# A change to a kernel

A Trainium2 kernel in raw Bass. Each change is traced through the code before it is run; then its result is given, and at the end why.

## The inputs

From the reference program:

~~~python
kernel_name = 'mk_recurrent_d1_jaxref_r4_9cc255'
~~~

The reference program's inputs, by name, type and shape:

~~~text
L0_attn_u: float32 [8, 1024, 256]
L0_attn_D: float32 [256]
L0_attn_Lambda_re: float32 [64]
L0_attn_Lambda_im: float32 [64]
L0_attn_log_dt: float32 [256]
L0_attn_W_re: float32 [256, 64]
L0_attn_W_im: float32 [256, 64]
L0_ffn_w_gate: float32 [704, 256]
L0_ffn_w_up: float32 [704, 256]
L0_ffn_w_down: float32 [256, 704]
~~~

## The kernel

This version passes the check below. Parts that the changes do not touch are left out, as marked.

~~~python
from contextlib import ExitStack
import numpy as np
import concourse.bass as bass
from concourse import mybir
F32 = mybir.dt.float32
F16 = mybir.dt.float16
BF16 = mybir.dt.bfloat16
U32 = mybir.dt.uint32
I32 = mybir.dt.int32
ALU = mybir.AluOpType
ACT = mybir.ActivationFunctionType
AX_X = mybir.AxisListType.X
AX_XY = mybir.AxisListType.XY
P = 128
SEQS, LSEQ, H = 8, 1024, 256
NT = SEQS * LSEQ // P
NP = NT // 2
BPS = LSEQ // P
TAPS = 128
NS = 64
I = 704
BLK = 16
NB = I // BLK
XB = H // BLK
KT = H // P
NC = 2 * (NB + XB)
RT = (I + P - 1) // P
NC11 = 2 * I // P
JO, JI = 8, 2
FH, FA = 4, 8
C2 = 2
NQ = H // C2
G8 = 8
EPS = 1e-5
TINY = 1e-12
SHRINK = 1.0 + 2.0 ** -22
XS = 2.0 ** 11
CS = 2.0 ** 8
MAGIC = 1.5 * 2.0 ** 23
SQ = 0.15625 * 2.0 ** 22
C0 = 1.375 * 2.0 ** 22
EXPONENT = 0x7F800000
EXP1 = 2.0 ** 23
PARTS = ((0, NQ // 2), (NQ // 2, NQ // 4 * 3), (NQ // 4 * 3, NQ))
class Steps:
    def __init__(self, eng, sem):
        self.eng, self.sem, self.n = eng, sem, 0
    def mark(self, ins):
        ins.then_inc(self.sem, 1)
        self.n = self.n + 1
        return ins
    def settle(self, upto=None):
        self.eng.wait_ge(self.sem, self.n if upto is None else upto)
def after(eng, sem, value):
    if not isinstance(value, int) or value > 0:
        eng.wait_ge(sem, value)
def build(nc, u, u_rev, D, Lre, Lim, logdt, Wre, Wim, wg, wu, wd, out):
    kpad = nc.dram_tensor("kpad", (H, 2, 3 * P), F16)
# ... lines 59 to 61 left out
    with ExitStack() as ctx:
        ctx.enter_context(nc.allow_non_contiguous_dma(reason="a small load of D"))
        def sb(name, shape, dt):
            return ctx.enter_context(nc.sbuf_tensor(name, shape, dt))
        def sem(name):
            return ctx.enter_context(nc.semaphore(name))
# ... lines 68 to 79 left out
        def carve(words):
            used[0] += words
            assert used[0] <= 14336
            return work[:, used[0] - words:used[0]]
# ... lines 84 to 88 left out
        LATE = used[0]
# ... lines 90 to 94 left out
        xhl = [xhl_words[:, 2 * H * i:2 * H * (i + 1)].bitcast(F16).rearrange("p (t c) -> p t c", t=2) for i in range(2)]
        xT_words = carve(4 * H)
        xT = [xT_words[:, 2 * H * i:2 * H * (i + 1)].bitcast(F16).rearrange("p (t c k) -> p t c k", t=2, c=4) for i in range(2)]
# ... lines 98 to 101 left out
        def small(words):
            su[0] += words
            assert su[0] <= 864
            return sm[:, su[0] - words:su[0]]
        HB, XH = slice(0, 2 * NB), slice(2 * NB, NC)
# ... lines 107 to 113 left out
        ps = ctx.enter_context(nc.psum_tensor("ps", [P, 4096], F32))
# ... lines 115 to 124 left out
        def by_two(tiles):
            return tiles.rearrange("p t (q c) -> p t q c", c=C2)
        def x_part(part, g):
            return xh[:, :, part, bass.ds(g * 4, 4), :].rearrange("p q t c -> p t q c")
# ... lines 129 to 149 left out
        k_free = sem("k_free")
        k_pad = sem("k_pad")
        k_zero = sem("k_zero")
        k_split = sem("k_split")
        k_dram = sem("k_dram")
        w_blk = sem("w_blk")
        k_max = sem("k_max")
# ... lines 157 to 170 left out
        w_tr = sem("w_tr")
        w_ca = sem("w_ca")
        con_ok = sem("con_ok")
        v_ok = sem("v_ok")
        q_ok = sem("q_ok")
        rn_ok = sem("rn_ok")
        nm_ok = sem("nm_ok")
        fl_ok = sem("fl_ok")
        ln_ok = sem("ln_ok")
        fl_in = sem("fl_in")
        k_am = sem("k_am")
        k_sc = sem("k_sc")
        a_xs = sem("a_xs")
        a_hi = sem("a_hi")
        a_lp = sem("a_lp")
        x_in = [sem(f"x_in{i}") for i in range(2)]
        x_n = sem("x_n")
        x_r = sem("x_r")
        x_hl = sem("x_hl")
        x_tp = sem("x_tp")
        x_tc = sem("x_tc")
        t_in = [sem(f"t_in{i}") for i in range(2)]
        cv_h = sem("cv_h")
        cv_e = sem("cv_e")
        gu_p = sem("gu_p")
        sg_a = sem("sg_a")
        h_v = sem("h_v")
        v_v = sem("v_v")
        sq_a = sem("sq_a")
        p2_v = sem("p2_v")
        gs_a = sem("gs_a")
        b6_v = sem("b6_v")
        tb_p = sem("tb_p")
        hl_v = sem("hl_v")
        hT_p = sem("hT_p")
        hT_a = sem("hT_a")
        dn_p = sem("dn_p")
        g_a = sem("g_a")
        o_in = sem("o_in")
        f_p = sem("f_p")
# ... lines 211 to 215 left out
        RW = RT * H
        WW = 2 * RW + 2 * I
        scr, late = [0], [LATE - 1024]
        def scratch(words):
            scr[0] += words
            assert scr[0] <= LATE - 1024
            return work[:, scr[0] - words:scr[0]]
        def lasting(words):
            late[0] += words
            assert late[0] <= LATE
            return work[:, late[0] - words:late[0]]
# ... lines 227 to 263 left out
        W_MATS = ((0, nbk), (nbk, 2 * nbk), (2 * nbk, WW // BLK))
        W_COLS = (slice(0, RW), slice(RW, 2 * RW), slice(2 * RW, WW))
# ... lines 266 to 272 left out
        def by_block(words, b0, b1):
            sc = wrs[:, b0:b1].rearrange("p (b k) -> p b k", k=1).to_broadcast([P, b1 - b0, BLK])
            return words.rearrange("p (b k) -> p b k", k=BLK), sc
        def part_of(cols, out, part, width, scale):
            q = r_f16[:, cols, :].rearrange("p (t b) k -> p t (b k)", b=width // BLK)
            o = out[:, :, part * width:(part + 1) * width]
            sc = scale[:, cols, :].rearrange("p c (o i) -> p c o i", o=1)
            return q, o, sc.to_broadcast([P, cols.stop - cols.start, JO, JI])
        def columns(x, ch):
            return slice(0 if ch else 2 * NB, NC if x else 2 * NB)
        def pieces(x, ch):
            c = columns(x, ch)
            if not ch:
                return [c]
            middle = NC // 2 if x else NB
            return [slice(0, middle), slice(middle, c.stop)]
        def pieces_before(it):
            return 2 * it + 1 if not isinstance(it, int) or it > 0 else it + 2
        C_GATE, C_FLOOR, C_DOWN, C_CONV, C_ROUND = range(5)
        w_out = []
        for n in range(8):
            mat, part, k = n // 4, n // 2 % 2, n % 2
            b = 512 * (n if n < 5 else n - 5)
            w_out.append((ps[:, b:b + I // 2].bitcast(F16), wgu[:, part, k, mat * I:mat * I + I]))
        DOWN_BANK = [512 * b for b in (4, 5, 6, 4, 5)]
        for n in range(5):
            dst, c0, chunks = (wdh, 4 * n, NC11) if n < 3 else (wdl, 4 * (n - 3), RT)
            c = min(4, chunks - c0)
            w_out.append((ps[:, DOWN_BANK[n]:DOWN_BANK[n] + 128 * c].bitcast(F16).rearrange("p (c h) -> p c h", h=H),
                          dst[:, c0:c0 + c, :]))
        block = ctx.enter_context(nc.Block())
        NF = NT // 4
        S_CONV = NP // 4
        PAIRS = (H // G8) // 3
        S_TAIL = S_CONV + 2 * PAIRS
        def groups_before(it):
            return min((it - S_CONV) // 2 * 3 + (it - S_CONV) % 2 * 2, H // G8) if it > S_CONV else 0
        def groups_of(it):
            return groups_before(it + 1) - groups_before(it)
        PEEL = 4
        TURNS = (2, 3, 0, 1)
        FIRST = NT // 4 - 2
        OPEN = (19, 24)
        LAST = ((NT - 8, NT - 6), (NT - 6, NT - 4), (NT - 4, NT - 2), (NT - 2, NT - 1), (NT - 1, NT))
        CLOSING = {S_TAIL: ((12, 0), (12, 1), (0, 2), (1, 2), (2, 2), (3, 2)),
                   S_TAIL + 1: ((4, 2), (5, 2), (6, 2), (7, 2)),
                   S_TAIL + 2: ((8, 2), (9, 2), (10, 2), (11, 2), (13, 0)),
                   S_TAIL + 3: ((12, 2), (13, 1), (13, 2))}
        @block.sync
        def _(sp):
            def load_x(p, par):
                after(sp, x_r, p - 1)
                sp.dma_start(xin[1 - par], u_t[:, bass.ds(p * 2, 2), :]).then_inc(x_in[par], 16)
            sp.dma_start(dt, bass.AP(logdt.tensor, logdt.offset, [[0, P], [1, H]])).then_inc(s_small, 16)
            for m, w in enumerate((Lre, Lim)):
                dst = (lre, lim)[m]
                for half in range(2):
                    sp.dma_start(dst[64 * half:64 * half + 64, :], w.rearrange("(n o) -> n o", o=1)).then_inc(s_small, 16)
            for m, w in enumerate((Wre, Wim)):
                for half in range(2):
                    sp.dma_start(wn[:, m, :, 64 * half:64 * half + 64],
                                 w.rearrange("(t p) n -> p t n", p=P)).then_inc(s_wn, 16)
            sp.wait_ge(s_const, 2)
            sp.dma_start(dk[0:P:FA, :], D.rearrange("(o g) -> o g", g=16)).then_inc(s_d, 16)
            for m, w in enumerate((wg, wu)):
                base = wraw[:, m * RW:(m + 1) * RW].rearrange("p (t k) -> p t k", k=H)
                sp.dma_start(base[:, 0:RT - 1, :], w[0:(RT - 1) * P, :].rearrange("(t p) k -> p t k", p=P)).then_inc(s_w, 16)
                sp.dma_start(base[0:I - (RT - 1) * P, RT - 1, :], w[(RT - 1) * P:I, :]).then_inc(s_w, 16)
            sp.dma_start(wraw[:, 2 * RW:].rearrange("p (t i) -> p t i", t=2),
                         wd.rearrange("(t p) i -> p t i", p=P)).then_inc(s_w, 16)
            for i in range(4):
                sp.dma_start(gbuf[:, 16 * i:16 * i + 16, :], urev[:, 16 * i:16 * i + 16, :]).then_inc(s_xa[i], 16)
            for p in range(2):
                load_x(p, p)
            sp.wait_ge(k_zero, 1)
            for lo in (0, 2 * P - 1):
                w = P - 1 if lo == 0 else P
                sp.dma_start(kpad.ap()[:, :, lo:lo + w].rearrange("(p a) b i -> p (a b) i", p=P),
                             zero.bitcast(F16).rearrange("p (r i) -> p r i", i=P)[:, :, 0:w]).then_inc(k_pad, 16)
            load_x(2, 0)
            def store_filter():
                sp.wait_ge(k_split, 3)
                for part, src in enumerate((kh, kl)):
                    for a in range(8):
                        sp.dma_start(
                            bass.AP(kpad, part * 3 * P + P - 1 + 16 * a, [[16 * 6 * P, 16], [6 * P, 16], [1, 16]]),
                            src[a:P:FA, :].rearrange("p (g b) -> p g b", b=16)).then_inc(k_dram, 16)
            def load_t(n, par):
                after(sp, cv_h, n - 1)
                sp.dma_start(tpl[par], bass.AP(kpad, n * (4 * 6 * P), [[1, P], [3 * P, 8], [1, 2 * P]])
                             ).then_inc(t_in[par], 16)
            def copy_input(i):
                if i < SEQS - 1:
                    sp.dma_start(out[i:i + 1], u[i:i + 1]).then_inc(o_in, 16)
            for it in range(PEEL):
                load_x(it + 3, (it + 1) % 2)
                if it == 2:
                    store_filter()
                copy_input(it)
            for it in range(PEEL, S_CONV):
                load_x(it + 3, (it + 1) % 2)
                copy_input(it)
            sp.wait_ge(k_pad, 32)
            sp.wait_ge(k_dram, 16 * 16)
            sp.wait_ge(w_ca, 13)
            load_t(0, 0)
            sp.wait_ge(x_hl, 2 * S_CONV + 4)
            load_t(1, 1)
            with sp.Fori(0, PAIRS - 1) as q:
                for par in range(2):
                    load_x(q * 2 + (S_CONV + par + 3), 1 - par)
                    for k in range(4 - 2 * par):
                        load_t(q * 6 + (4 * par + k + 2), k % 2)
            for it in range(S_TAIL - 2, NP - 3):
                load_x(it + 3, (it + 1) % 2)
                for n in range(2 * groups_before(it) + 2, min(2 * groups_before(it + 1) + 2, H // 4)):
                    load_t(n, n % 2)
            for n in range(2 * groups_before(NP - 3) + 2, H // 4):
                load_t(n, n % 2)
            sp.wait_ge(cv_h, H // 4)
            sp.dma_start(u_last, u_t[:, NT - 8:NT, :]).then_inc(u_in, 16)
            for n, (t0, t1) in enumerate(LAST):
                sp.wait_ge(f_t, n + 1)
                sp.dma_start(out_t[:, t0:t1, :], gbuf[:, t0:t1, :]).then_inc(f_st, 16)
            sp.wait_ge(f_st, 16 * len(LAST))
        @block.gpsimd
        def _(pool):
            own = Steps(pool, pool_n)
            nc.gpsimd.memset(dk, 0.0).then_inc(s_const, 1)
            for t in (id16[:], id32):
                own.mark(nc.gpsimd.memset(t, 0.0))
                own.settle()
                own.mark(nc.gpsimd.affine_select(out=t, in_=t, compare_op=ALU.not_equal, fill=1.0, base=0,
                                                 pattern=[[-1, P]], channel_multiplier=1))
            own.mark(nc.gpsimd.memset(flip, 0.0))
            own.settle()
            own.mark(nc.gpsimd.affine_select(out=flip, in_=flip, compare_op=ALU.not_equal, fill=1.0, base=1 - P,
# ... lines 410 to 412 left out
            def tables(it, x, ch):
                cols = columns(x, ch)
                pool.wait_ge(b6_v, it + 1)
                after(pool, hl_v, it - 1)
                pool.wait_ge(x_hl, it * 2 + 4 if x else 2 * NP)
                if ch:
                    after(pool, p2_v, it - 1)
                    own.mark(nc.gpsimd.tensor_scalar(ei.bitcast(I32), mt.bitcast(I32), 1.0 / EXP1, None, ALU.mult))
                if x:
                    own.mark(nc.gpsimd.tensor_scalar(s_[:, XH], b6[:, XH], XS, None, ALU.mult))
                if ch:
                    own.settle()
# ... lines 425 to 435 left out
                if ch:
                    after(pool, gs_a, it - 1)
                    nc.gpsimd.tensor_scalar(p2.bitcast(I32), ei.bitcast(I32), EXP1, None, ALU.mult).then_inc(p2_v, 1)
            def a_low(g):
                pool.wait_ge(a_hi, g + 1)
                nc.gpsimd.tensor_tensor(x_part(1, g), by_two(gbuf[:, 4 * g:4 * g + 4, :]), x_part(0, g), ALU.subtract
                                        ).then_inc(a_lp, 1)
            def gated(n, part):
                q0, q1 = PARTS[part]
                pool.wait_ge(g_a, n * 4 + 4)
                pool.wait_ge(cv_e, q1 * C2 // G8)
                gc = by_two(gbuf[:, 4 * n:4 * n + 4, :])[:, :, q0:q1, :]
                yc = yv[:, q0:q1, 4 * n:4 * n + 4, :].rearrange("p q t c -> p t q c")
                nc.gpsimd.tensor_tensor(gc, gc, yc, ALU.mult).then_inc(f_p, 1)
            def add_out(t0, t1):
                nc.gpsimd.dma_start(out_t[:, t0:t1, :], gbuf[:, t0:t1, :], accum_op=ALU.add).then_inc(f_out, 16)
# ... lines 452 to 474 left out
            def some_gated(it):
                room = 4
                ready = [(n, part) for n, part in todo if 4 * n + 3 <= it * 2 - 5 and it >= OPEN[part]]
                for n, part in sorted(ready, key=lambda job: (job[1], job[0])):
                    room -= 2 if part == 0 else 1
                    if room < 0:
                        break
                    gated(n, part)
                    todo.remove((n, part))
                    made[0] += 1
            def closing_gated(it):
                assert not todo
                for n, part in CLOSING[it]:
                    gated(n, part)
                    made[0] += 1
                    if part == 2 and n % 2:
                        stores.append(n // 2 * 8)
            def some_stores():
                if stores:
                    pool.wait_ge(f_p, made[0])
                    if sent[0] == 0:
                        pool.wait_ge(o_in, 16 * (SEQS - 1))
                for t0 in stores:
                    add_out(t0, t0 + 8)
                    sent[0] += 1
                stores.clear()
            for it in range(NP + 1):
                tables(it, it < NP - 2, it >= 1)
                some_stores()
                if it < NP - 2:
                    pool.wait_ge(x_hl, 2 * (it + 3))
                elif it < NP:
                    pool.wait_ge(hl_v, it)
                if it < S_CONV:
                    a_low(it * 2)
                    a_low(it * 2 + 1)
                if OPEN[0] <= it < S_TAIL:
                    some_gated(it)
                elif S_TAIL <= it < NP:
                    closing_gated(it)
                    if it == NP - 1:
# ... lines 516 to 519 left out
        def _(act):
            def a_scale(g):
                for t in range(4):
                    tile = gbuf[:, bass.ds(g * 4 + t, 1), :].rearrange("p o h -> p (o h)")
                    ins = nc.scalar.activation(tile, tile, ACT.Identity, scale=rs_c[:, bass.ds(g * 4 + t, 1)],
                                               bias=nm_c[:, bass.ds(g * 4 + t, 1)])
                ins.then_inc(a_xs, 1)
            def a_high(g, count):
                act.wait_ge(a_xs, count)
                if isinstance(g, int) and g == 0:
                    act.wait_ge(k_max, 1)
                    act.wait_ge(w_ca, 13)
                nc.scalar.activation(x_part(0, g), by_two(gbuf[:, bass.ds(g * 4, 4), :]), ACT.Copy).then_inc(a_hi, 1)
            def x_norm(p, par):
                act.wait_ge(x_in[par], (p - par) * 8 + 16)
                for t in range(2):
                    tile = xin[1 - par][:, t, :]
                    ins = nc.scalar.activation(tile, tile, ACT.Identity, scale=rstd[:, bass.ds(p * 2 + t, 1)],
                                               bias=nmr[:, bass.ds(p * 2 + t, 1)])
                ins.then_inc(x_n, 1)
            def x_copy(p, par):
                act.wait_ge(x_tp, p + 1)
                after(act, gu_p, p * 2 - 2)
                nc.scalar.copy(xT[par], p_xT).then_inc(x_tc, 1)
            def h_copy(n, par, src=p_hT):
                act.wait_ge(hT_p, n + 1)
                after(act, dn_p, n - 1)
                nc.scalar.copy(hT[par], src).then_inc(hT_a, 1)
            def silu_gate(m):
                act.wait_ge(gu_p, m + 1)
                after(act, h_v, m)
                nc.scalar.activation(sg, p_gu[:, 0:I], ACT.Silu, scale=con[:, C_GATE:C_GATE + 1]).then_inc(sg_a, 1)
            def silu_out(n, t, par, src=None):
                act.wait_ge(dn_p, n + 1)
                nc.scalar.activation(gbuf[:, bass.ds(n, 1), :].rearrange("p o h -> p (o h)"),
                                     p_dn[:, t, :] if src is None else src, ACT.Silu,
                                     scale=gsc[par][:, t:t + 1]).then_inc(g_a, 1)
            def square(it, pp, x, ch, n):
                if n == 0:
                    after(act, hl_v, it - 1)
                    after(act, x_hl, it * 2 + 4 if x else 2 * NP)
                c = pieces(x, ch)[n]
                act.wait_ge(v_v, pieces_before(it) + (n + 1))
                nc.scalar.activation(d_bf[:, c], by_blk[pp][:, c], ACT.Square,
                                     scale=float(SQ ** 0.5)).then_inc(sq_a, 1)
            def down_scale(p, par):
                act.wait_ge(p2_v, p + 1)
                after(act, g_a, p * 2 - 2)
                nc.scalar.activation(gsc[par], p2, ACT.Copy, scale=con[:, C_DOWN:C_DOWN + 1]).then_inc(gs_a, 1)
            def y_copy(c8):
                act.wait_ge(cv_h, c8 * 2 + 2)
                nc.scalar.activation(yv[:, bass.ds(c8 * 4, 4), :, :].rearrange("p q t c -> p q c t"),
                                     p_cv.rearrange("p (q c) t -> p q c t", c=C2), ACT.Copy,
                                     scale=con[:, C_CONV:C_CONV + 1]).then_inc(cv_e, 1)
            def step(it, par, x, xt, xn, gu, ch, td, a2=False, cv=0, c0=None, td1=True, first=True, more=None):
                if td:
                    h_copy(it * 2 - 4, 0)
                if a2 and first:
                    a_scale(it * 2)
                if gu and first:
                    silu_gate(it * 2)
                square(it, 1 - par, x, ch, 0)
                if ch:
                    square(it, 1 - par, x, ch, 1)
                if td and td1:
                    if a2:
                        after(act, a_lp, it)
                    silu_out(it * 2 - 5, 1, 1 - par)
                if xt:
                    x_copy(it + 1, 1 - par)
                if cv:
                    y_copy(c0)
                if xn:
                    x_norm(it + 3, 1 - par)
                if a2:
                    scaled = it + 7 if isinstance(it, int) and it < 2 else it + (NT // 8 + 1)
                    if not first:
                        a_high(it * 2, scaled)
                if more is not None:
                    a_scale(more)
                if gu:
                    silu_gate(it * 2 + 1)
                if td:
                    h_copy(it * 2 - 3, 1)
                if a2:
                    if first:
                        a_high(it * 2, scaled)
                    a_high(it * 2 + 1, scaled)
                if td:
                    if a2:
                        act.wait_ge(a_lp, it)
                    silu_out(it * 2 - 4, 0, par)
                if ch:
                    down_scale(it - 1, 1 - par)
                if cv == 2:
                    y_copy(c0 + 1)
            act.wait_ge(s_small, 16 * 5)
            nc.scalar.activation(dt, dt, ACT.Exp).then_inc(k_exp, 1)
# ... lines 618 to 655 left out
            def weights_out(ns):
                for n in ns:
                    act.wait_ge(w_tr, n + 1)
                    src, dst = w_out[n]
                    nc.scalar.copy(dst, src).then_inc(w_ca, 1)
            def high(m):
                act.wait_ge(w_g, m + 1)
                nc.scalar.copy(gu_hi[m], wraw[:, W_COLS[m]]).then_inc(w_h, 1)
            high(0)
            act.wait_ge(k_pad, 32)
            x_norm(1, 1)
            a_scale(7)
            high(1)
            weights_out(range(0, 6))
            square(-2, 1, True, False, 0)
            weights_out(range(6, 8))
            a_scale(9)
            x_copy(0, 0)
            a_scale(11)
            act.wait_ge(w_g, 3)
            for k in range(2):
                nc.scalar.copy(dn_hi[k], dn_src).then_inc(w_h, 1)
            a_scale(0)
            square(-1, 0, True, False, 0)
            weights_out(range(8, 11))
            x_norm(2, 0)
            act.wait_ge(w_lo, 3)
            silu_gate(0)
            weights_out(range(11, 13))
            x_copy(1, 1)
            act.wait_ge(k_sc, 1)
            nc.scalar.activation(kt, kt, ACT.Copy, scale=mxs).then_inc(k_split, 1)
            act.wait_ge(k_split, 1)
            nc.scalar.copy(kh, kt).then_inc(k_split, 1)
            for it in range(PEEL):
                step(it, it % 2, True, it >= 1, True, True, it >= 1, it >= 2, a2=True, td1=it >= 3, first=it >= 1,
                     more=13 if it == 1 else None)
                if it == 1:
                    a_scale(15)
            with act.Fori(0, (S_CONV - PEEL) // 2) as q:
                for par in range(2):
                    step(q * 2 + (PEEL + par), par, True, True, True, True, True, True, a2=True)
            act.wait_ge(con_ok, 1)
            with act.Fori(0, PAIRS) as q:
                for par in range(2):
                    step(q * 2 + (S_CONV + par), par, True, True, True, True, True, True, cv=2 - par, c0=q * 3 + 2 * par)
            for it in range(S_TAIL, NP - 2):
                step(it, it % 2, True, True, it < NP - 3, True, True, True, cv=groups_of(it), c0=groups_before(it))
            step(NP - 2, 0, False, True, False, True, True, True)
            step(NP - 1, 1, False, False, False, True, True, True)
            h_copy(NT - 4, 0)
            silu_out(NT - 5, 1, 1)
            square(NP, 1, False, True, 0)
            h_copy(NT - 3, 1)
            square(NP, 1, False, True, 1)
            silu_out(NT - 4, 0, 0)
            silu_out(NT - 3, 1, 0, p_dn2)
            down_scale(NP - 1, 1)
            for t in range(2):
                h_copy(NT - 2 + t, t, (p_hT, p_hT2)[t])
            for t in range(2):
                silu_out(NT - 2 + t, t, 1, (None, p_dn2)[t])
        @block.vector
        def _(dve):
            own = Steps(dve, dve_n)
            V = nc.vector
            def scales(it, pp, x, ch):
                cols = columns(x, ch)
# ... lines 724 to 729 left out
                own.settle()
                floor = fl_p if ch else fl
                own.mark(V.scalar_tensor_tensor(s_[:, cols], bm[:, cols], SHRINK / 6.0, floor[:, cols], ALU.mult, ALU.max))
                own.settle()
                own.mark(V.reciprocal(rs[:, cols], s_[:, cols]))
            def scales_and_largest(it, pp, x, ch):
# ... lines 736 to 744 left out
                if ch:
                    own.mark(ins)
                    own.settle()
                    V.tensor_reduce(mt, b6[:, HB].rearrange("p (t b) -> p t b", t=2), AX_X, ALU.max).then_inc(b6_v, 1)
                else:
                    ins.then_inc(b6_v, 1)
                    dve.wait_ge(b6_v, it + 1)
                own.mark(V.reciprocal(rs_p[:, cols], b6[:, cols]))
            def inverse(pp, x, ch, rs=rs):
                own.settle()
                for c in pieces(x, ch):
                    v = by_blk[pp][:, c]
                    sc = rs[:, c].rearrange("p (c k) -> p c k", k=1).to_broadcast([P, c.stop - c.start, BLK])
                    V.tensor_tensor(v, v, sc, ALU.mult).then_inc(v_v, 1)
            def twice(cols):
                return s_[:, cols].rearrange("p (c i) -> p c i", i=1).to_broadcast([P, cols.stop - cols.start, JI])
            def scale_hi(cols):
                own.settle()
                own.mark(V.tensor_scalar(shi[:, cols, :], twice(cols), XS, None, ALU.mult))
                own.settle()
            def scale_lo(cols):
                own.mark(V.scalar_tensor_tensor(slo[:, cols, :], twice(cols), XS, shi[:, cols, :], ALU.mult, ALU.subtract))
            def round_a(it, pp, n, c):
                dve.wait_ge(sq_a, pieces_before(it) + (n + 1))
                v = by_blk[pp][:, c]
                own.mark(V.scalar_tensor_tensor(v, d_bf[:, c], C0, v, ALU.add, ALU.subtract))
            def round_b(pp, c, seen):
                own.settle(seen)
                return V.scalar_tensor_tensor(r_f16[:, c], d_bf[:, c], C0, by_blk[pp][:, c], ALU.add, ALU.subtract)
            def x_parts(p, par):
                dve.wait_ge(x_r, p + 1)
                after(dve, x_tp, p - 1)
                for part, scale in enumerate((shi, slo)):
                    q, o, sc = part_of(XH, xhl[par], part, H, scale)
                    V.tensor_tensor(o, q, sc, ALU.mult).then_inc(x_hl, 1)
            def x_first(p):
                scales(p - 2, 1 - p, True, False)
                inverse(1 - p, True, False)
            def x_second(p):
                scale_hi(XH)
                scale_lo(XH)
                round_a(p - 2, 1 - p, 0, XH)
                round_b(1 - p, XH, own.n).then_inc(x_r, 1)
                own.settle()
            def h_mult(m, t, par):
                dve.wait_ge(sg_a, m + 1)
                V.tensor_tensor(vb[par][:, I * t:I * t + I], sg, p_gu[:, I:2 * I], ALU.mult).then_inc(h_v, 1)
            def h_parts(p, par, only=(0, 1)):
                own.settle()
                after(dve, hT_p, p * 2 - 2)
                t0, t1 = only[0], only[-1] + 1
                for part, scale in enumerate((shi, slo)):
                    q, o, sc = part_of(slice(NB * t0, NB * t1), hilo[par][:, t0:t1], part, I, scale)
                    ins = V.tensor_tensor(o, q, sc, ALU.mult)
                    own.mark(ins) if part == 0 else ins.then_inc(hl_v, 1)
            own.mark(V.memset(fl[:, XH], TINY))
            own.mark(V.memset(fl[:, HB], 0.0))
# ... lines 802 to 840 left out
            for m, (a, b) in enumerate(W_MATS):
                ins = V.tensor_reduce(mxi[:, m:m + 1], wbm[:, a:b], AX_X, ALU.max)
                own.mark(ins) if m < 2 else ins.then_inc(w_max, 1)
            def statistics(i):
                dve.wait_ge(s_xa[i], 16)
                for t in range(NT // 4 * i, NT // 4 * (i + 1)):
                    own.mark(V.bn_stats(stt[:, t * 6:t * 6 + 6], gbuf[:, t, :]))
            def largest_of_rows(made, n, done):
                dve.wait_ge(made, 1)
                own.mark(V.tensor_reduce(mrow[0:n, 0:1], p_row[0:n, :], AX_X, ALU.max))
                own.settle()
                V.tensor_copy(row[0:n, :], mrow[0:n, 0:1].to_broadcast([n, P])).then_inc(done, 1)
# ... lines 853 to 860 left out
            own.settle()
            own.mark(V.tensor_scalar(mean, mean, 0.5, None, ALU.mult))
            own.mark(V.scalar_tensor_tensor(rq, rq, 0.25, rq, ALU.mult, ALU.mult))
            own.mark(V.tensor_scalar(va, va, 1.0 / H, EPS, ALU.mult, ALU.add))
            own.settle()
            V.tensor_tensor(va, va, rq, ALU.add).then_inc(v_ok, 1)
            def powers(cols):
                own.mark(V.tensor_scalar(mxo[:, cols], p_all[:, cols], 1e-30, None, ALU.max))
                own.settle()
                own.mark(V.tensor_scalar(mp2[:, cols].bitcast(U32), mxo[:, cols].bitcast(U32), EXPONENT, None,
                                         ALU.bitwise_and))
                own.settle()
                own.mark(V.reciprocal(minv[:, cols], mp2[:, cols]))
# ... lines 874 to 900 left out
            def round_matrix(m):
                v, d = wraw[:, W_COLS[m]], w_d16[m]
                dve.wait_ge(w_sq, m + 1)
                own.settle()
                own.mark(V.scalar_tensor_tensor(v, d, C0, v, ALU.add, ALU.subtract))
                own.settle()
                own.mark(V.scalar_tensor_tensor(v, d, C0, v, ALU.add, ALU.subtract))
                own.settle()
                q, sc = by_block(v, W_MATS[m][0], W_MATS[m][1])
                V.tensor_tensor(q, q, sc, ALU.mult).then_inc(w_g, 1)
            def low(m):
                lo, src, hi = ((gu_lo[0], wraw[:, W_COLS[0]], gu_hi[0]), (gu_lo[1], wraw[:, W_COLS[1]], gu_hi[1]),
                               (dn_lo, dn_src, dn_hi[0]))[m]
                dve.wait_ge(w_h, m + 1)
                V.tensor_tensor(lo, src, hi, ALU.subtract).then_inc(w_lo, 1)
# ... lines 916 to 944 left out
            own.settle()
            V.tensor_scalar(con[:, C_CONV:C_CONV + 1], mp2[:, 3:4], 1.0 / (XS * CS), None, ALU.mult).then_inc(con_ok, 1)
            V.tensor_scalar(mxs, minv[:, 3:4], XS, None, ALU.mult).then_inc(k_sc, 1)
            def step(it, par, x, gu, ch, first=True):
                pp = 1 - par
                cols, parted = columns(x, ch), pieces(x, ch)
                scales_and_largest(it, pp, x, ch)
                inverse(pp, x, ch, rs_p)
                if gu and first:
                    h_mult(it * 2, 0, par)
                for n, c in enumerate(parted):
                    round_a(it, pp, n, c)
                last = round_b(pp, cols, own.n)
                dve.wait_ge(tb_p, it + 1)
                if x:
                    last.then_inc(x_r, 1)
                else:
                    own.mark(last)
                if ch:
                    if x:
                        dve.wait_ge(x_r, it + 3)
                    h_parts(it - 1, pp)
                if x:
                    own.settle()
                    x_parts(it + 2, par)
                if gu:
                    h_mult(it * 2 + 1, 1, par)
            dve.wait_ge(fl_in, 2)
            for it in range(PEEL):
                start = own.n
                step(it, it % 2, True, True, it >= 1, it >= 1)
            per_step = own.n - start
            def loop(s0, s1):
                start = own.n
                with dve.Fori(0, (s1 - s0) // 2) as q:
                    for par in range(2):
                        own.n = q * (2 * per_step) + (start + par * per_step)
                        step(q * 2 + (s0 + par), par, True, True, True)
                own.n = start + per_step * (s1 - s0)
            loop(PEEL, NP - 2)
            step(NP - 2, 0, False, True, True)
            step(NP - 1, 1, False, True, True)
            def gate_y(t0, t1):
                dve.wait_ge(g_a, t1)
                gc = by_two(gbuf[:, t0:t1, :])
                return V.tensor_tensor(gc, gc, yv[:, :, t0:t1, :].rearrange("p q t c -> p t q c"), ALU.mult)
            def finish(n):
                t0, t1 = LAST[n]
                gate_y(t0, t1).then_inc(f_y, 1)
                dve.wait_ge(f_y, n + 1)
                V.tensor_tensor(gbuf[:, t0:t1, :], gbuf[:, t0:t1, :], u_last[:, t0 - (NT - 8):t1 - (NT - 8), :], ALU.add
                                ).then_inc(f_t, 1)
            scales_and_largest(NP, 1, False, True)
            inverse(1, False, True, rs_p)
            dve.wait_ge(cv_e, H // G8)
            dve.wait_ge(u_in, 16)
            for t, c in enumerate(pieces(False, True)):
                round_a(NP, 1, t, c)
                own.mark(round_b(1, c, own.n))
# ... lines 1004 to 1009 left out
        def _(pe):
            T = nc.tensor
# ... lines 1012 to 1032 left out
            def transposed_gate_up(n):
                mat, part, k = n // 4, n // 2 % 2, n % 2
                pe.wait_ge((w_h, w_lo)[part], mat + 1)
                src = (st_hi, st_lo)[part].rearrange("p (m t k c) -> p m t k c", m=2, t=RT, k=KT)
                dst = w_out[n][0]
                for t in range(RT):
                    w = min(P, I - t * P)
                    last = T.transpose(dst[:, t * P:t * P + w], src[0:w, mat, t, k, :], id16[0:w, 0:w])
                last.then_inc(w_tr, 1)
            def transposed_down(n):
                pe.wait_ge(*((w_h, 4) if n < 3 else (w_lo, 3)))
                src, c0, chunks = (sd_hi, 4 * n, NC11) if n < 3 else (sd_lo, 4 * (n - 3), RT)
                dst = ps[:, DOWN_BANK[n]:DOWN_BANK[n] + 512].bitcast(F16).rearrange("p (c h) -> p c h", h=H)
                for c in range(c0, min(c0 + 4, chunks)):
                    for t in range(2):
                        last = T.transpose(dst[:, c - c0, t * P:t * P + P], src[:, t, c * P:c * P + P], id16[:])
                last.then_inc(w_tr, 1)
            for n in range(0, 8):
                if n >= 5:
                    pe.wait_ge(w_ca, n - 4)
                transposed_gate_up(n)
            def x_transpose(p, par):
                pe.wait_ge(x_hl, p * 2 + 2)
                after(pe, x_tc, p)
                after(pe, hT_a, p * 2 - 5)
                for t in range(2):
                    for c in range(4):
                        last = T.transpose(p_xT[:, t, c, :], xhl[par][:, t, c * P:c * P + P], id16[:])
                last.then_inc(x_tp, 1)
            def gate_up(m, t, par, first):
                if first is not None:
                    pe.wait_ge(x_tc, first)
                after(pe, h_v, m)
                spans = [(0, 512), (512, 1024), (1024, 2 * I)]
                todo = [(0, 0), (0, 1), (1, 0), (1, 1), (2, 0), (3, 0)]
                for n, (c, part) in enumerate(todo):
                    for a, b in spans:
                        last = T.matmul(p_gu[:, a:b], xT[par][:, t, c, :], wgu[:, part, c % 2, a:b],
                                        start=(n == 0), stop=(n == len(todo) - 1))
                last.then_inc(gu_p, 1)
            def h_transpose(n, t, par, dst=p_hT, copied=None):
                after(pe, hT_a, n if dst is p_hT else n - 1)
                if copied is not None:
                    pe.wait_ge(x_tc, copied)
                for c in range(NC11):
                    last = T.transpose(dst[:, c, :], hilo[par][:, t, c * P:c * P + P], id16[:])
                last.then_inc(hT_p, 1)
            def down(n, t, dst=None):
                dst = p_dn[:, t, :] if dst is None else dst
                pe.wait_ge(hT_a, n + 1)
                if dst is not p_dn2:
                    after(pe, g_a, n)
                for c in range(NC11):
                    T.matmul(dst, hT[t][:, c, :], wdh[:, c, :], start=(c == 0), stop=False)
                for c in range(RT):
                    last = T.matmul(dst, hT[t][:, c, :], wdl[:, c, :], start=False, stop=(c == RT - 1))
                last.then_inc(dn_p, 1)
            def conv(c8, half):
                pe.wait_ge(t_in[half], c8 * 16 + 16)
                if half == 0:
                    after(pe, cv_e, c8)
                for c in range(4):
                    col = xh[:, (c8 * 4 + half * 2) + c // 2, :, :, c % 2]
                    dst = p_cv[:, 4 * half + c, :]
                    dst1 = dst.rearrange("p (s b) -> p s b", b=BPS)[:, :, 1:BPS]
                    for n, (tp, xp) in enumerate(((0, 0), (0, 1), (1, 0))):
                        T.matmul(dst, tpl[half][:, 2 * c + tp, 0:P], col[:, xp, :],
                                 start=(n == 0), stop=False)
                    for n, (tp, xp) in enumerate(((0, 0), (0, 1), (1, 0))):
                        before = col[:, xp, :].rearrange("p (s b) -> p s b", b=BPS)[:, :, 0:BPS - 1]
                        last = T.matmul(dst1, tpl[half][:, 2 * c + tp, P:2 * P], before, start=False, stop=(n == 2))
                last.then_inc(cv_h, 1)
            def keep_running(count):
                for n in range(count):
                    T.matmul(ps[:, 1024:1024 + H], id16[:], wdh[:, n % NC11, :], start=True, stop=True)
            def step(it, par, x, gu, td, cv=0):
                if td:
                    pe.wait_ge(hl_v, it - 1)
                    h_transpose(it * 2 - 4, 0, par, copied=min(it + 1, NP))
                if gu:
                    gate_up(it * 2, 0, par, it + 1)
                if x:
                    x_transpose(it + 1, 1 - par)
                if cv:
                    pe.wait_ge(a_lp, NT // 4)
                    conv(groups_before(it), 0)
                if td and it > 2:
                    down(it * 2 - 5, 1)
                if cv:
                    conv(groups_before(it), 1)
                if gu:
                    gate_up(it * 2 + 1, 1, par, None)
                if td:
                    h_transpose(it * 2 - 3, 1, par, copied=it + 2 if x else None)
                if cv == 2:
                    conv(groups_before(it) + 1, 0)
                if td:
                    down(it * 2 - 4, 0)
                if cv == 2:
                    conv(groups_before(it) + 1, 1)
            x_transpose(0, 0)
            pe.wait_ge(w_ca, 8)
            gate_up(0, 0, 0, 1)
            pe.wait_ge(w_pad, 1)
            transposed_down(0)
            pe.wait_ge(k_free, 1)
            transposed_down(1)
            pe.wait_ge(k_max, 1)
            T.transpose(p_row[0:1, :], mxi[:, 3:4], id32).then_inc(k_row1, 1)
            transposed_down(2)
            pe.wait_ge(k_one, 1)
            T.transpose(p_all[:, 3:4], row[0:1, :], id32[0:1, 0:1]).then_inc(k_all, 1)
            pe.wait_ge(w_ca, 9)
            transposed_down(3)
            pe.wait_ge(w_ca, 10)
            transposed_down(4)
            x_transpose(1, 1)
            gate_up(1, 1, 0, None)
            pe.wait_ge(w_ca, 13)
            for it in range(1, NP - 1):
                step(it, it % 2, True, True, it >= 2, groups_of(it) if it >= S_CONV else 0)
            step(NP - 1, 1, False, True, True)
            step(NP, 0, False, False, True)
            down(NT - 3, 1, p_dn2)
            pe.wait_ge(h_v, NT)
            for t in range(2):
                keep_running(6 + 2 * t)
                pe.wait_ge(hl_v, NP + t)
                h_transpose(NT - 2 + t, t, 1, (p_hT, p_hT2)[t])
            for t in range(2):
                if t == 1:
                    pe.wait_ge(g_a, NT - 2)
                down(NT - 2 + t, t, (None, p_dn2)[t])
_INS = ["L0_attn_u", "L0_attn_D", "L0_attn_Lambda_re", "L0_attn_Lambda_im", "L0_attn_log_dt", "L0_attn_W_re",
        "L0_attn_W_im", "L0_ffn_w_gate", "L0_ffn_w_up", "L0_ffn_w_down"]
def kernel(**inputs):
    import concourse.bacc as bacc
    from concourse.bass_utils import run_bass_kernel_spmd
    nc = bacc.Bacc("TRN2", target_bir_lowering=False, num_devices=1)
    arrays = {name: np.ascontiguousarray(inputs[name]) for name in _INS}
    u = _INS[0]
    rev = np.ascontiguousarray(arrays[u].reshape(NT, P, H)[:, ::-1])
    args = []
    for name in _INS:
        a = arrays[name]
        args.append(nc.dram_tensor(name, a.shape, mybir.dt.from_np(a.dtype), kind="ExternalInput").ap())
    arrays["u_rev"] = rev
    args.insert(1, nc.dram_tensor("u_rev", rev.shape, F32, kind="ExternalInput").ap())
    out = nc.dram_tensor("out", (SEQS, LSEQ, H), F32, kind="ExternalOutput").ap()
# ... lines 1182 to 1185 left out
~~~

## The check

Each version is built for the chip and then run in the instruction-level simulator with its race detector on. The run must end, and the outputs must be finite and agree with the reference within bounds. A version can fail by a data race, a semaphore race, a deadlock, NaN or inf, wrong values, a read of memory that it has not written, or a refusal by the build. The simulator fills memory that was never written with NaN and refuses most reads of bytes that still belong to an earlier tile.

## Change 1, to the kernel above

~~~diff
--- before.py
+++ after.py
@@ -189,6 +189,7 @@
         x_hl = sem("x_hl")
         x_tp = sem("x_tp")
         x_tc = sem("x_tc")
+        x_td = [sem(f"x_td{i}") for i in range(2)]
         t_in = [sem(f"t_in{i}") for i in range(2)]
         cv_h = sem("cv_h")
         cv_e = sem("cv_e")
@@ -364,31 +365,29 @@
             def copy_input(i):
                 if i < SEQS - 1:
                     sp.dma_start(out[i:i + 1], u[i:i + 1]).then_inc(o_in, 16)
-            for it in range(PEEL):
-                load_x(it + 3, (it + 1) % 2)
+            def x_transpose(p):
+                sp.wait_ge(x_hl, p * 2 + 2)
+                sp.wait_ge(gu_p, p * 2 - 2)
+                sp.dma_start_transpose(xT[p % 2].rearrange("p t c k -> p (t c) k"),
+                                       xhl[p % 2].rearrange("p t c -> p (t c)")).then_inc(x_td[p % 2], 16)
+            for it in range(NP - 2):
+                if it < NP - 3:
+                    load_x(it + 3, (it + 1) % 2)
+                x_transpose(it + 2)
                 if it == 2:
                     store_filter()
-                copy_input(it)
-            for it in range(PEEL, S_CONV):
-                load_x(it + 3, (it + 1) % 2)
-                copy_input(it)
-            sp.wait_ge(k_pad, 32)
-            sp.wait_ge(k_dram, 16 * 16)
-            sp.wait_ge(w_ca, 13)
-            load_t(0, 0)
-            sp.wait_ge(x_hl, 2 * S_CONV + 4)
-            load_t(1, 1)
-            with sp.Fori(0, PAIRS - 1) as q:
-                for par in range(2):
-                    load_x(q * 2 + (S_CONV + par + 3), 1 - par)
-                    for k in range(4 - 2 * par):
-                        load_t(q * 6 + (4 * par + k + 2), k % 2)
-            for it in range(S_TAIL - 2, NP - 3):
-                load_x(it + 3, (it + 1) % 2)
-                for n in range(2 * groups_before(it) + 2, min(2 * groups_before(it + 1) + 2, H // 4)):
-                    load_t(n, n % 2)
-            for n in range(2 * groups_before(NP - 3) + 2, H // 4):
-                load_t(n, n % 2)
+                if it < S_CONV:
+                    copy_input(it)
+                if it == S_CONV - 1:
+                    sp.wait_ge(k_pad, 32)
+                    sp.wait_ge(k_dram, 16 * 16)
+                    sp.wait_ge(w_ca, 13)
+                    load_t(0, 0)
+                    sp.wait_ge(x_hl, 2 * S_CONV + 4)
+                    load_t(1, 1)
+                if it >= S_CONV:
+                    for n in range(2 * groups_before(it) + 2, min(2 * groups_before(it + 1) + 2, H // 4)):
+                        load_t(n, n % 2)
             sp.wait_ge(cv_h, H // 4)
             sp.dma_start(u_last, u_t[:, NT - 8:NT, :]).then_inc(u_in, 16)
             for n, (t0, t1) in enumerate(LAST):
@@ -571,7 +570,7 @@
                 nc.scalar.activation(yv[:, bass.ds(c8 * 4, 4), :, :].rearrange("p q t c -> p q c t"),
                                      p_cv.rearrange("p (q c) t -> p q c t", c=C2), ACT.Copy,
                                      scale=con[:, C_CONV:C_CONV + 1]).then_inc(cv_e, 1)
-            def step(it, par, x, xt, xn, gu, ch, td, a2=False, cv=0, c0=None, td1=True, first=True, more=None):
+            def step(it, par, x, xn, gu, ch, td, a2=False, cv=0, c0=None, td1=True, first=True, more=None):
                 if td:
                     h_copy(it * 2 - 4, 0)
                 if a2 and first:
@@ -585,8 +584,6 @@
                     if a2:
                         after(act, a_lp, it)
                     silu_out(it * 2 - 5, 1, 1 - par)
-                if xt:
-                    x_copy(it + 1, 1 - par)
                 if cv:
                     y_copy(c0)
                 if xn:
@@ -688,21 +685,21 @@
             act.wait_ge(k_split, 1)
             nc.scalar.copy(kh, kt).then_inc(k_split, 1)
             for it in range(PEEL):
-                step(it, it % 2, True, it >= 1, True, True, it >= 1, it >= 2, a2=True, td1=it >= 3, first=it >= 1,
+                step(it, it % 2, True, True, True, it >= 1, it >= 2, a2=True, td1=it >= 3, first=it >= 1,
                      more=13 if it == 1 else None)
                 if it == 1:
                     a_scale(15)
             with act.Fori(0, (S_CONV - PEEL) // 2) as q:
                 for par in range(2):
-                    step(q * 2 + (PEEL + par), par, True, True, True, True, True, True, a2=True)
+                    step(q * 2 + (PEEL + par), par, True, True, True, True, True, a2=True)
             act.wait_ge(con_ok, 1)
             with act.Fori(0, PAIRS) as q:
                 for par in range(2):
-                    step(q * 2 + (S_CONV + par), par, True, True, True, True, True, True, cv=2 - par, c0=q * 3 + 2 * par)
+                    step(q * 2 + (S_CONV + par), par, True, True, True, True, True, cv=2 - par, c0=q * 3 + 2 * par)
             for it in range(S_TAIL, NP - 2):
-                step(it, it % 2, True, True, it < NP - 3, True, True, True, cv=groups_of(it), c0=groups_before(it))
-            step(NP - 2, 0, False, True, False, True, True, True)
-            step(NP - 1, 1, False, False, False, True, True, True)
+                step(it, it % 2, True, it < NP - 3, True, True, True, cv=groups_of(it), c0=groups_before(it))
+            step(NP - 2, 0, False, False, True, True, True)
+            step(NP - 1, 1, False, False, True, True, True)
             h_copy(NT - 4, 0)
             silu_out(NT - 5, 1, 1)
             square(NP, 1, False, True, 0)
@@ -773,7 +770,10 @@
                 return V.scalar_tensor_tensor(r_f16[:, c], d_bf[:, c], C0, by_blk[pp][:, c], ALU.add, ALU.subtract)
             def x_parts(p, par):
                 dve.wait_ge(x_r, p + 1)
-                after(dve, x_tp, p - 1)
+                if isinstance(p, int) and p < 4:
+                    after(dve, x_tp, p - 1)
+                else:
+                    dve.wait_ge(x_td[par], (p - par) * 8 - 16)
                 for part, scale in enumerate((shi, slo)):
                     q, o, sc = part_of(XH, xhl[par], part, H, scale)
                     V.tensor_tensor(o, q, sc, ALU.mult).then_inc(x_hl, 1)
@@ -1061,7 +1061,10 @@
                 last.then_inc(x_tp, 1)
             def gate_up(m, t, par, first):
                 if first is not None:
-                    pe.wait_ge(x_tc, first)
+                    if first <= 2:
+                        pe.wait_ge(x_tc, first)
+                    else:
+                        pe.wait_ge(x_td[par], (first - 1 - par) * 8)
                 after(pe, h_v, m)
                 spans = [(0, 512), (512, 1024), (1024, 2 * I)]
                 todo = [(0, 0), (0, 1), (1, 0), (1, 1), (2, 0), (3, 0)]
@@ -1105,14 +1108,12 @@
             def keep_running(count):
                 for n in range(count):
                     T.matmul(ps[:, 1024:1024 + H], id16[:], wdh[:, n % NC11, :], start=True, stop=True)
-            def step(it, par, x, gu, td, cv=0):
+            def step(it, par, gu, td, cv=0):
                 if td:
                     pe.wait_ge(hl_v, it - 1)
-                    h_transpose(it * 2 - 4, 0, par, copied=min(it + 1, NP))
+                    h_transpose(it * 2 - 4, 0, par, copied=2)
                 if gu:
                     gate_up(it * 2, 0, par, it + 1)
-                if x:
-                    x_transpose(it + 1, 1 - par)
                 if cv:
                     pe.wait_ge(a_lp, NT // 4)
                     conv(groups_before(it), 0)
@@ -1123,7 +1124,7 @@
                 if gu:
                     gate_up(it * 2 + 1, 1, par, None)
                 if td:
-                    h_transpose(it * 2 - 3, 1, par, copied=it + 2 if x else None)
+                    h_transpose(it * 2 - 3, 1, par, copied=2)
                 if cv == 2:
                     conv(groups_before(it) + 1, 0)
                 if td:
@@ -1150,9 +1151,9 @@
             gate_up(1, 1, 0, None)
             pe.wait_ge(w_ca, 13)
             for it in range(1, NP - 1):
-                step(it, it % 2, True, True, it >= 2, groups_of(it) if it >= S_CONV else 0)
-            step(NP - 1, 1, False, True, True)
-            step(NP, 0, False, False, True)
+                step(it, it % 2, True, it >= 2, groups_of(it) if it >= S_CONV else 0)
+            step(NP - 1, 1, True, True)
+            step(NP, 0, False, True)
             down(NT - 3, 1, p_dn2)
             pe.wait_ge(h_v, NT)
             for t in range(2):
~~~

### Trace

1. Hunks in order.
- Semaphores: `x_td[0..1]` added.
- Sync: a new `x_transpose(p)` DMA-transposes `xhl[p % 2]` into `xT[p % 2]` for p = 2..31. Three loops and a `Fori` become one unrolled loop over 30 trips, with `load_x`, `store_filter`, `copy_input` and `load_t` merged in.
- ACT: `step` loses `xt` and `x_copy(it + 1, ...)`; all calls are shortened.
- DVE: `x_parts` waits on `x_tp` for p < 4, else on `x_td[par]`.
- PE: `gate_up` waits on `x_tc` for first <= 2, else on `x_td[par]`. `step` loses `x` and `x_transpose`, and `copied` becomes 2 in both h transposes.

2. Shapes and legality of the new operand. `xhl[i]` is 512 words, 1024 fp16, seen as [128, 1024]. `xT[i]` is [128, 8, 128] fp16 after `"p t c k -> p (t c) k"`. The PE form wrote `p_xT[:, t, c, :]` from `xhl[par][:, t, c * P:c * P + P]`. With column block j = 4t + c, a blockwise transpose gives xT[q, j, k] = xhl[k, 128j + q], the same content. The Trainium skill's DMA page asks for an HWDGE issuer, an SBUF destination, a 2-byte dtype, a partition dim multiple of 16 and 32-byte alignment. SP, SBUF, fp16 and 128 meet the first four. The two halves lie 2048 bytes apart, so alignment rests on the carve base, whose preceding lines are partly left out. The builder's exact convention for a 3-D output is not printed; the shape agrees with the blockwise reading.

3. Are two transpose streams in flight? That page warns that two streams corrupt each other silently. Only SP issues transposes here; the printed Pool DMA is an accumulate and the printed ACT code issues none. One stream, and no remote writes are printed.

4. Source ready and destination free. `sp.wait_ge(x_hl, p * 2 + 2)`: `x_parts(p)` is two increments, so p = 2 needs 6, both parts of p = 0, 1, 2. Destination: xT[0] was last read by `gate_up(0)` and `gate_up(1)`, and `gu_p, 2*2 - 2 = 2` covers both. p = 3 needs 4, tiles 2 and 3; p = 31 needs 60, tiles 58 and 59 of pair 29, same parity. ACT's writes by `x_copy(0)` and `x_copy(1)` precede those matmuls through `x_tc`. Ordered.

5. Consumer counts. x_td[0] after p = 2, 4, ..., 30 is 16, 32, ..., 240, which is 8p. x_td[1] after p = 3, 5, ..., 31 is 16, ..., 240, which is 8(p - 1). PE waits `(first - 1 - par) * 8` with first = it + 1: it = 2 gives 16, it = 3 gives 16, it = 17 gives 128, it = 31 gives 240. Each is the full count including the matching transpose. it = 1 has first = 2 and takes `x_tc` 2, produced by the retained `x_copy(1, 1)`; the first call uses 1. The second tile of a pair passes None and follows the first on PE.

6. Could a later transpose fill a count early on a shared semaphore? Transpose p + 2 is issued only after gu_p >= 2p + 2. The matmuls of pair p had waited for transpose p in full, so never two in flight on one x_td. No semaphore race.

7. DVE overwriting xhl. p = 2 waits x_tp 1 and p = 3 waits 2, both PE transposes still present. p = 4 waits `4*8 - 16` = 16 on x_td[0], transpose 2; p = 5 waits (5-1)*8 - 16 = 16 on x_td[1], transpose 3. In the dynamic loop p starts at 6: 32, transpose 4. p = 31: 224, transpose 29. The previous reader is covered each time. `own` counts are untouched, so `per_step` stays uniform.

8. What did the removed x_copy and PE waits also order? `copied` guarded a PSUM area shared between p_xT and p_hT. After p = 1 nothing writes or reads p_xT in the main loop, so x_tc >= 2 before the first h_transpose at it = 2 suffices, and the old x_transpose wait on hT_a has nothing left to guard. p_hT reuse still waits hT_a; p_gu waits h_v; p_cv waits cv_e; p_dn waits g_a. For the tail tiles p_hT2 and p_dn2, whose addresses are left out: could they touch p_cv while the last `y_copy` runs? step(NP) waits hT_a >= 60, whose h_copy(59) lies in ACT step 31, behind every y_copy (last at or before step 29) in ACT's FIFO. Closed there.

9. ACT `square` still waits x_hl and sq_a/hl_v explicitly. It did not get x_hl only through x_copy.

10. Does the serialised sync queue deadlock? Trip 0: load_x(3) needs x_r 2; transpose 2 needs x_hl 6 (DVE step 0) and gu_p 2, from `gate_up(1, ...)` before the PE loop. Trip 1: x_r 3, then x_hl 8 and gu_p 4, produced in DVE and PE step 1. ACT's x_norm(4) in step 1 needs load_x(4), first in trip 1, which needs only trip 0. Trip 2 reaches `store_filter` after transpose 4, gu_p 6 in PE step 2. k_split comes from setup work, its third increment in left-out lines; no printed line before that increment waits on k_dram.

11. The filter loads, the likeliest cycle. Trip 7 ends with load_t(0) and load_t(1). In PE step 8, conv(0, 0) and conv(0, 1) precede `gate_up(17)`; both loads are already issued. Trip 8: transpose 10 waits gu_p 18, met after those convs; then loads n = 2..5 wait cv_h 1, 2, 3, 4. conv(1, 0) and conv(1, 1) run after gate_up(17) and need only loads 2 and 3. Trip 9: transpose 11 waits gu_p 20; conv(2, *) before it needs loads 4 and 5, issued in trip 8; then loads 6 and 7. The pattern repeats. For DVE step 8, x_parts(10) needs transpose 8 from trip 6. No cycle.

12. Could ACT be stuck in x_norm(it + 3) while PE needs a later ACT item of the same step? load_x(it + 3) leads trip it, and trip it - 1 ended on cv_h from PE step it - 1. That end needs at most work of ACT step it - 1, whose own x_norm(it + 2) was loaded at the start of trip it - 1. Closed.

13. Load coverage. Trip 28: groups_before 30 to 32, n = 62, 63. Trip 29: empty range (66 to 64). Earlier ranges adjoin, so 64 loads, and tpl reuse is held by cv_h >= n - 1. load_x runs for it < 29, p up to 31, as before; copy_input covers 0..6, o_in 112.

14. Weighing. No fault found. The riskiest access is the SP transpose writing `xT`, closed by `sp.wait_ge(gu_p, p * 2 - 2)` and `x_td`. The residual doubt is the builder's acceptance and layout of an SBUF-to-SBUF transpose with a 3-D output. The forecast is a pass.

Verdict before the run: it passes the check (chance of passing: 77 in 100).

### Result

The version passed the check.

## Why change 1 passed

A near version deadlocked:

~~~text
DeadlockException: Deadlock detected!
simulate(): machine quiescent with 41 timeline(s) still parked — deadlock:
  core 0 I-151: parked on SemWait { wait: SyncWait { sync_type: semaphore, id: 173, ant_name: Some("gu_p"), wait_mode: sem_ge_imm, wait_value: Some(18), wait_reg: None }, receive_overhead_ns: 0 }
  core 0 I-2655: parked on SemWait { wait: SyncWait { sync_type: semaphore, id: 174, ant_name: Some("sg_a"), wait_mode: sem_ge_reg, wait_value: None, wait_reg: Some("DVE_tmp_2615") }, receive_overhead_ns: 7 }
[cut]
~~~

From that version to this one:

~~~diff
--- before.py
+++ after.py
@@ -384,5 +384,5 @@
                     sp.wait_ge(w_ca, 13)
                     load_t(0, 0)
-                if it == S_CONV:
+                    sp.wait_ge(x_hl, 2 * S_CONV + 4)
                     load_t(1, 1)
                 if it >= S_CONV:
~~~

The easiest place to break is where the in-order sync stream meets the first convolution. `x_transpose(10)` in trip `it == 8` waits for `gu_p` 18, which only `gate_up(17)` supplies. PE step 8 runs `gate_up(16)`, then `conv(0, 0)` and `conv(0, 1)`, and only then `gate_up(17)`. `conv(0, 1)` waits `t_in[1]` 16, which is `load_t(1, 1)`. This version issues that load in trip 7, ahead of `x_transpose(10)`, so the cycle never forms. The added `sp.wait_ge(x_hl, 2 * S_CONV + 4)` is 20, already met by `x_transpose(9)`.

The near version put `load_t(1, 1)` under `if it == S_CONV:`, behind `x_transpose(10)`. Sync then waits for 18, PE waits for the load, and `gu_p` stays at 17. The message shows I-151 parked on `gu_p` 18, likely that sync wait. I-2655, parked on `sg_a` through a DVE register, is likely `h_mult(17)`: `silu_gate(17)` also needs `gu_p` 18, and on ACT it stands behind `y_copy(0)`, which waits for `cv_h` 2 and so for `conv(0, 1)`. The PE wait is not in the printed part of the message.

The deciding rule comes from the code: an instruction queued behind a wait on one engine cannot supply what that wait depends on. Later trips hold because each trip's loads are issued before the convolutions of the next step's first half.

The trace in hindsight. The forecast was right. Step 11 decided it: both first loads are issued before trip 8's wait for `gu_p` 18, and its counts (loads 2 to 5, then 6 and 7) recompute.

Step 9 is false: "still waits x_hl and sq_a/hl_v". `square` waits `hl_v`, `x_hl` and `v_v`; it increments `sq_a`. Step 1 miscounts: the diff replaces four top-level Python loops on sync, the last being the `for n` loop of `load_t`, and the `Fori`, not three loops and a `Fori`. Neither slip changes the verdict.

Step 2 rested on a guess about the transpose's 3-D output layout and on a left-out carve base; the pass settles both for the build and simulator, not for a chip. Step 8 leaned on left-out PSUM addresses and step 10 on the left-out `k_split` increment; the pass shows no race or deadlock there in the simulator.

To carry over. When waits on compute progress are merged into an in-order DMA-issuing stream, check for each wait that every load the awaited instruction's engine needs before it is issued earlier in that stream, above all at the first trip of a new phase.
